# A change to a kernel

A Trainium2 kernel in raw Bass. Each change is traced through the code before it is run; then its result is given, and at the end why.

## The inputs

From the reference program:

~~~python
kernel_name = 'mk_decoder_preln_d1_seqx_r2_c53a22'
~~~

The reference program's inputs, by name, type and shape:

~~~text
x: float32 [8, 224, 512]
ctx_1024: float32 [8, 750, 512]
mask_BxS2_bk0: bool [8, 750]
L0_attn_qkv_w: float32 [768, 512]
L0_attn_qkv_alpha: float32 [768, 1]
L0_attn_bias_q: float32 [1, 16, 1, 1]
L0_attn_bias_k: float32 [1, 16, 1, 1]
L0_attn_q_alpha: float32 [1, 16, 1, 1]
L0_attn_q_zp: float32 [1, 16, 1, 1]
L0_attn_k_alpha: float32 [1, 16, 1, 1]
L0_attn_k_zp: float32 [1, 16, 1, 1]
L0_attn_v_alpha: float32 [1, 16, 1, 1]
L0_attn_v_zp: float32 [1, 16, 1, 1]
L0_attn_attn_alpha: float32 [1, 16, 1, 1]
L0_attn_attn_zp: float32 [1, 16, 1, 1]
L0_attn_proj_w: float32 [512, 256]
L0_attn_proj_b: float32 [512]
L0_attn_proj_alpha: float32 [512, 1]
L0_xattn_Wq: float32 [512, 32]
L0_xattn_bq: float32 [32]
L0_xattn_Wk: float32 [512, 32]
L0_xattn_bk: float32 [32]
L0_xattn_Wv: float32 [512, 32]
L0_xattn_bv: float32 [32]
L0_xattn_Wout: float32 [512, 512]
L0_xattn_bout: float32 [512]
L0_ffn_gamma: float32 [512]
L0_ffn_beta: float32 [512]
L0_ffn_Wr: float32 [512, 8]
L0_ffn_br: float32 [8]
L0_ffn_W1: float32 [8, 512, 2048]
L0_ffn_b1: float32 [8, 2048]
L0_ffn_W2: float32 [8, 2048, 512]
L0_ffn_b2: float32 [8, 512]
~~~

## The kernel

This version passes the check below. Parts that the changes do not touch are left out, as marked.

~~~python
from contextlib import ExitStack
import concourse.bass as bass
from concourse import mybir
F32 = mybir.dt.float32
F16 = mybir.dt.float16
BF16 = mybir.dt.bfloat16
I32 = mybir.dt.int32
U32 = mybir.dt.uint32
U8 = mybir.dt.uint8
ALU = mybir.AluOpType
ACT = mybir.ActivationFunctionType
AX = mybir.AxisListType
EPS_LN = 1e-5
EPS_SIGMA = 1e-8
MAGIC = 12582912.0
Q4 = (-8.0, 7.0)
Q8 = (-128.0, 127.0)
MASKED = -1e-32
class Uses:
    def __init__(self, order):
        self.bank, self.nth, self.per_batch = {}, {}, {}
        for name, bank in order:
            self.bank[name] = bank
            self.nth[name] = self.per_batch.get(bank, 0)
            self.per_batch[bank] = self.nth[name] + 1
    def before(self, name, n):
        return n * self.per_batch[self.bank[name]] + self.nth[name]
    def upto(self, name, n):
        return n * self.per_batch[self.bank[name]] + self.nth[name] + 1
def decoder_layer(nc, A, out, scr):
    BATCH, SEQ, DIM = A["x"].shape
    CTX = A["ctx"].shape[1]
    O3 = A["qkv_w"].shape[0]
    CH = O3 // 3
    HEADS = A["q_alpha"].shape[1]
    HD = CH // HEADS
    PT = SEQ // 2
    TILES = BATCH * 2
    C4 = DIM // 128
    OC = O3 // 128
    XD = A["Wq"].shape[1]
    XREP = DIM // XD
    KC = 6
    KT = CTX // KC
    EXPERTS, _, FF = A["W1"].shape
    SCALE = float(HD) ** -0.5
    INV_SQRT_DIM = float(DIM) ** -0.5
    assert PT == 112 and KT == 125 and DIM == 512 and HD == 16 and XD == 32 and EXPERTS == 8
    SLOT = 128
    PICKS = 2 * BATCH * SEQ
    FFN_TILES = PICKS // SLOT + EXPERTS
    FC = FF // 128
    PIECE = C4 * 128 + DIM
    NSTAGE = 2
    EACH = 2
    ATT = 16
    STEPS = ATT + 8
    SRING, PRING = 2, 3
    CTXT_AT = {0: 0, 1: 1, 4: 2, 8: 3, 10: 4, 11: 5}
    KV_AT = {12: 0, 14: 1}
    KVN_AT, COV_AT = 16, 18
    XT_AT = {2: 0, 3: 1}
    QKV_AT = {5: 0, 6: 1, 7: 2}
    CLIP_AT, VN_AT = 8, 9
    SPLIT_AT = {9: 0, 20: 1}
    EARLY = EACH * (BATCH - 2)
# ... lines 67 to 82 left out
    U = Uses(order)
    with ExitStack() as ctx:
        def sb(name, shape, dt):
            return ctx.enter_context(nc.sbuf_tensor(name, shape, dt))
        def sem(name):
            return ctx.enter_context(nc.semaphore(name))
        B = [ctx.enter_context(nc.psum_tensor(f"bank{i}", [128, 512], F32)) for i in range(8)]
# ... lines 90 to 123 left out
        betab = sb("betab", [PT, DIM], F32)
# ... lines 125 to 138 left out
        w_exp = sb("w_exp", [128, 2, 2, FC, PIECE], F16)
        zeros16 = w_exp[:, 0, 0, 0, :]
        stage = sb("stage", [128, NSTAGE, PIECE], F32)
        pick = sb("pick", [PT, TILES, 2, EXPERTS], F32)
        score = sb("score", [PT, TILES, 2], F32)
        WORK_WORDS = 9220
        class Region:
            def __init__(self, whole):
                self.whole, self.at = whole, 0
            def take(self, parts, n, dt=F32):
                words = n if dt in (F32, I32, U32) else (n + 1) // 2
                t = self.whole[0:parts, self.at:self.at + words]
                self.at += words
                assert self.at <= self.whole.shape[1], self.at
                return t if dt == F32 else t.bitcast(dt)
        lent = Region(w_exp[:, 1].rearrange("p a f n -> p (a f n)").bitcast(F32))
# ... lines 155 to 161 left out
        raw_at, q_at = lent.at, KC * DIM
# ... lines 163 to 165 left out
        x2n = lent.take(PT, 2 * DIM).rearrange("p (j c) -> p j c", j=2)
# ... lines 167 to 170 left out
        own = Region(work[:, :])
        kvN = own.take(KT, KC * (2 * XD + 1)).rearrange("p (k d) -> p k d", k=KC)
        xpb = own.take(PT, 2 * DIM).rearrange("p (j c) -> p j c", j=2)
        x1s = [own.take(PT, 2 * DIM).rearrange("p (j c) -> p j c", j=2) for _ in range(2)]
        x2 = own.take(PT, 2 * DIM).rearrange("p (j c) -> p j c", j=2)
# ... lines 176 to 180 left out
        def tokens_last(region):
            return region.take(128, 2 * SEQ, F16).rearrange("p (o t) -> p o t", o=2)
        def tokens_first(region):
            return region.take(PT, 2 * CH, F16).rearrange("p (j c) -> p j c", j=2)
# ... lines 185 to 218 left out
        prep = Region(lent.whole[:, raw_at:])
# ... lines 220 to 225 left out
        ffn = Region(work[:, :])
# ... lines 227 to 249 left out
        NOUT = 2
        fin = Region(work[:, :])
# ... lines 252 to 256 left out
        coefT = stage[0:2 * EXPERTS].rearrange("p s n -> p (s n)")[:, 0:TILES * PT].rearrange("p (t n) -> p t n", t=TILES)
        coef = sb("coef", [PT, TILES, 2 * EXPERTS], F32)
        ssum = sb("ssum", [PT, TILES], F32)
        pos = sb("pos", [PT, TILES, 2], U32)
        zero_at = sb("zero_at", [EXPERTS, 1], U32)
        tile_tab = sb("tile_tab", [1, EXPERTS + 1], I32)
        expert_of = sb("expert_of", [1, FFN_TILES], I32)
        b1T = sb("b1T", [128, EXPERTS * FC], F32)
        xs_back = lent.whole[0:PT, 0:TILES * DIM].bitcast(F16).rearrange("p (t c) -> p t c", t=TILES)
        print("left", nc.sbuf_bytes_remaining, own.at, ffn.at, fin.at, lent.at, raw_at, q_at, prep.at)
        loaded = sem("loaded")
        consts = sem("consts")
        prep_v = sem("prep_v")
        prep_p = sem("prep_p")
        ctx_loaded = sem("ctx_loaded")
        x_loaded = sem("x_loaded")
        stats = [sem(f"stats{k}") for k in range(4)]
        eps_added = [sem(f"eps_added{k}") for k in range(4)]
        rstd_ready = [sem(f"rstd_ready{k}") for k in range(4)]
        normed = [sem(f"normed{k}") for k in range(4)]
# ... lines 277 to 283 left out
        ra_ready = sem("ra_ready")
        affine_done = sem("affine_done")
        p_ready = sem("p_ready")
        av_done = sem("av_done")
        x1_ready = sem("x1_ready")
        x1b_ready = sem("x1b_ready")
        sg_ready = sem("sg_ready")
        diag_ready = sem("diag_ready")
        res_ready = sem("res_ready")
        gam_ready = sem("gam_ready")
        xn4_ready = sem("xn4_ready")
        xsh_ready = sem("xsh_ready")
        xs_ready = sem("xs_ready")
        res_stored = sem("res_stored")
        xs_stored = sem("xs_stored")
        mlg_ready = sem("mlg_ready")
        pe_ready = sem("pe_ready")
        picked = sem("picked")
        va = sem("va")
        vb = sem("vb")
        xr_loaded = sem("xr_loaded")
        zero_filled = sem("zero_filled")
        piece_loaded = [sem(f"piece_loaded{k}") for k in range(NSTAGE)]
        high_done = sem("high_done")
        split_done = sem("split_done")
# ... lines 309 to 328 left out
        y_gathered = [sem(f"y_gathered{r}") for r in range(NOUT)]
        c_filled = sem("c_filled")
        c_drained = sem("c_drained")
        numbered = sem("numbered")
        route_filled = sem("route_filled")
        route = sem("route")
        out_stored = [sem(f"out_stored{r}") for r in range(NOUT)]
        vc = sem("vc")
        vx = sem("vx")
        VA_STEPS, VB_STEPS, VC_STEPS, VX_STEPS = 3, 2 * ATT, 11, 1
        PREP_V = 5
        CONSTS = 24
        block = ctx.enter_context(nc.Block())
        x_rows = A["x"].rearrange("b (j p) c -> p b j c", p=PT)
        ctx_rows = A["ctx"].rearrange("b (k p) c -> p b k c", p=KT)
        res_rows = scr["res"].rearrange("(b j p) c -> p b j c", p=PT, j=2)
        xs_rows = scr["xs"].rearrange("(b j p) c -> p b j c", p=PT, j=2)
        xs_all = scr["xs"].rearrange("(t p) c -> p t c", p=PT)
        res_all = scr["res"].rearrange("(t p) c -> p t c", p=PT)
# ... lines 348 to 352 left out
        def load_piece(sp, e, f, k):
            sp.dma_start(stage[:, k, 0:C4 * 128].rearrange("p (e f c m) -> p e f c m", e=1, f=1, c=C4),
                         w1_all[:, bass.ds(e, 1), bass.ds(f, 1)]).then_inc(piece_loaded[k], 16)
            sp.dma_start(stage[:, k, C4 * 128:PIECE].unsqueeze(1).unsqueeze(1),
                         w2_all[:, bass.ds(e, 1), bass.ds(f, 1)]).then_inc(piece_loaded[k], 16)
        def row(name):
            v = A[name]
            return v.rearrange("c u -> u c") if len(v.shape) == 2 else v.rearrange("(u c) -> u c", u=1)
        def col(name):
            return A[name].rearrange("(c u) -> c u", u=1)
        def over(v, parts):
            return v.to_broadcast([parts, v.shape[1]])
        def wait_apart(eng, *waits):
            waits = [(s, eng.to_reg(value)) for s, value in waits]
            eng.wait_ge(loaded, LOADED)
            for s, value in waits:
                eng.wait_ge(s, value)
# ... lines 370 to 387 left out
            (wq2[:, :, :], A["Wq"].rearrange("(c p) d -> p c d", p=128)),
            (bq2[:, :], col("bq")),
            (wr[:, :, :], A["Wr"].rearrange("(c p) e -> p c e", p=128)),
        ]
        for i, name in enumerate(("q_alpha", "q_zp", "k_alpha", "k_zp", "v_alpha", "v_zp", "bias_q", "bias_k")):
            loads.append((headp[:, i:i + 1], A[name].rearrange("a h b c -> h (a b c)")))
        for i, name in enumerate(("attn_alpha", "attn_zp", "v_alpha", "q_alpha", "k_alpha")):
            loads.append((rowp[:, i, :], over(A[name].rearrange(by_head), PT)))
        LOADED = 16 * len(loads)
        def pipeline(eng, early, late, context, cross, project):
            def batch(n, b, first=False, last=False):
                for q in range(STEPS + 1):
                    if q < STEPS:
                        early(q, n, b)
                    if q > 0:
                        context(q - 1, n, b)
                        if not first:
                            cross(q - 1, n - 1, 1 - b)
                        if not last:
                            project(q - 1, n + 1, 1 - b)
                    if q < STEPS:
                        late(q, n, b)
            for q in range(STEPS):
                project(q, 0, 0)
            batch(0, 0, first=True)
            with eng.Fori(0, (BATCH - 2) // 2) as m:
                batch(2 * m + 1, 1)
                batch(2 * m + 2, 0)
            batch(BATCH - 1, 1, last=True)
            for q in range(STEPS):
                cross(q, BATCH - 1, 1)
        @block.sync
        def _(sp):
# ... lines 421 to 423 left out
            def load_x(n):
                sp.dma_start(x_in.unsqueeze(1), x_rows[:, bass.ds(n, 1)]).then_inc(x_loaded, 16)
            def load_ctx(n):
                sp.dma_start(ctx_in.unsqueeze(1), ctx_rows[:, bass.ds(n, 1)]).then_inc(ctx_loaded, 16)
            def load_residual(n):
                sp.dma_start(xpb.unsqueeze(1), x_rows[:, bass.ds(n, 1)]).then_inc(xr_loaded, 16)
            def store_batch(n, b):
                sp.wait_ge(res_ready, n + 1)
                sp.dma_start(res_rows[:, bass.ds(n, 1)], x1s[b].unsqueeze(1)).then_inc(res_stored, 16)
                sp.wait_ge(xs_ready, n + 1)
                sp.dma_start(xs_rows[:, bass.ds(n, 1)], xs.unsqueeze(1)).then_inc(xs_stored, 16)
            def load_early(i):
                for k in range(EACH):
                    sp.wait_ge(split_done, i)
                    load_piece(sp, 0, i + k, k)
            def batch(n, b, more_x=True, more=True, before=True):
                if more_x:
                    sp.wait_ge(normed[0], n + 2)
                    load_x(n + 2)
                if more:
                    last = ("ctxT", KC - 1)
                    sp.wait_ge(filled[U.bank[last]], U.upto(last, n))
                    load_ctx(n + 1)
                if before:
                    if more:
                        load_early(EACH * (n - 1))
                    store_batch(n - 1, 1 - b)
                if more:
                    sp.wait_ge(x1_ready, 2 * (n + 1))
                    load_residual(n + 1)
            load_x(0)
            load_ctx(0)
            load_residual(0)
            sp.wait_ge(consts, CONSTS)
            sp.dma_start(xg_all, zeros16.unsqueeze(1).to_broadcast([SLOT, FFN_TILES + 2, 2 * DIM])).then_inc(zero_filled, 16)
            sp.wait_ge(normed[0], 1)
            load_x(1)
            batch(0, 0, before=False)
# ... lines 462 to 468 left out
            for i in range(EARLY, FC, EACH):
                load_early(i)
            sp.wait_ge(res_stored, 16 * BATCH)
            sp.wait_ge(xs_stored, 16 * BATCH)
            sp.wait_ge(picked, BATCH)
            sp.dma_start(xs_back, xs_all).then_inc(back_loaded, 16)
            sp.dma_start(b1raw, A["b1"].rearrange("e (f p) -> (e f) p", p=128)).then_inc(b1_loaded, 16)
            with sp.Fori(1, EXPERTS) as e:
                with sp.Fori(0, FC // NSTAGE) as i:
                    for k in range(NSTAGE):
                        sp.wait_ge(split_done, e * FC + i * NSTAGE + k - (NSTAGE - 1))
                        load_piece(sp, e, i * NSTAGE + k, k)
            sp.wait_ge(y_stored, 16 * FFN_TILES)
            sp.dma_start(crow[EXPERTS:2 * EXPERTS, :], A["b2"]).then_inc(b2_loaded, 16)
            with sp.Fori(0, TILES // NOUT) as i:
                for r in range(NOUT):
                    sp.wait_ge(c_drained, NOUT * i)
                    sp.dma_start(rs[:, r:r + 1], res_all[:, bass.ds(NOUT * i + r, 1)]).then_inc(res_loaded[r], 16)
                for r in range(NOUT):
                    sp.wait_ge(c_drained, NOUT * i + r + 1)
                    sp.dma_start(out_all[:, bass.ds(NOUT * i + r, 1)], oo[:, r:r + 1]).then_inc(out_stored[r], 16)
            for r in range(NOUT):
                sp.wait_ge(out_stored[r], 16 * TILES // NOUT)
        @block.gpsimd
        def _(pool):
# ... lines 494 to 522 left out
                pool.wait_ge(consts, 19 + a)
            g.tensor_copy(ident16[:, :], ident[:, :]).then_inc(consts, 1)
            g.memset(zeros16, 0.0).then_inc(consts, 1)
            pool.wait_ge(loaded, LOADED)
            def rstd_of(k, n):
                wait_apart(pool, (stats[k], n + 1))
                g.tensor_scalar(ve[:, k], mv[:, k, :, 1], EPS_LN, None, ALU.add).then_inc(eps_added[k], 1)
                pool.wait_ge(eps_added[k], n + 1)
                g.tensor_tensor(rstd[:, k], ve[:, k], powm[0:PT, :], ALU.pow).then_inc(rstd_ready[k], 1)
            def split_piece(w, f, k, i):
                f = bass.ds(f, 1)
                pool.wait_ge(piece_loaded[k], 32 * i + 32)
                g.tensor_scalar(w[:, 0, f, :], stage[:, k:k + 1, :], 1.0, 0.0, ALU.mult, ALU.add).then_inc(high_done, 1)
                pool.wait_ge(high_done, NSTAGE * i + k + 1)
                g.tensor_tensor(w[:, 1, f, :], stage[:, k:k + 1, :], w[:, 0, f, :], ALU.subtract).then_inc(split_done, 1)
            def more(n):
                return not isinstance(n, int) or n < BATCH - 2
            def project(q, n, b):
                if q == 0:
                    rstd_of(0, n)
            def context(q, n, b):
                pass
            def early(q, n, b):
                if q == 1:
                    pool.wait_ge(xr_loaded, 16 * (n + 1))
                    for j in range(2):
                        last = g.tensor_tensor(xpb[:, j], xpb[:, j], projb[:, :], ALU.add)
                    last.then_inc(xpb_ready, 1)
                if q in (15, 23):
# ... lines 552 to 555 left out
                    j = q // 8 - 1
                    g.tensor_tensor(x1s[b][:, j], x1s[b][:, j], xpb[:, j], ALU.add).then_inc(x1_ready, 1)
            def late(q, n, b):
                q -= 1
                if 0 <= q < ATT:
                    if q >= PRING:
                        u = ("pt", q - PRING)
                        pool.wait_ge(filled[U.bank[u]], U.upto(u, n))
                    wait_apart(pool, (ra_ready, n * ATT + q + 1))
                    for h in range(2):
                        H = 2 * (q % 8) + h
                        last = g.tensor_scalar(Pb[0:PT, q % PRING, h], Eb[0:PT, q % PRING, h],
                                               ra[:, q, h:h + 1], zH[:, H:H + 1], ALU.mult, ALU.add)
                    last.then_inc(affine_done, 1)
            def cross(q, n, b):
                if q == 0:
                    rstd_of(1, n)
                if q == 1:
                    pool.wait_ge(x1_ready, 2 * (n + 1))
                    for j in range(2):
                        last = g.tensor_tensor(x2[:, j], x1s[b][:, j], boutb[:, :], ALU.add)
                    last.then_inc(x1b_ready, 1)
                if q == 6:
                    pool.wait_ge(drained[U.bank["var"]], U.upto("var", n))
                    g.tensor_tensor(sg, vr, powh[0:PT, :], ALU.pow).then_inc(sg_ready, 1)
                if q == 16:
                    rstd_of(2, n)
                if q == 17:
                    pool.wait_ge(normed[2], n + 1)
                    for j in range(2):
                        last = g.tensor_tensor(x1s[b][:, j], x2[:, j], x2n[:, j], ALU.add)
                    last.then_inc(res_ready, 1)
                    rstd_of(3, n)
                if q == 18:
                    pool.wait_ge(gam_ready, n + 1)
                    for j in range(2):
                        last = g.tensor_tensor(x2n[:, j], x2n[:, j], betab[:, :], ALU.add)
                    last.then_inc(xn4_ready, 1)
                if q in SPLIT_AT and more(n):
                    k = SPLIT_AT[q]
                    if k == 0:
                        pool.wait_ge(zero_filled, 16)
                    split_piece(w_exp[:, 0], EACH * n + k, k, n)
            pipeline(pool, early, late, context, cross, project)
            for i in range(EARLY, FC):
                split_piece(w_exp[:, 0], i, i % NSTAGE, i // NSTAGE)
            pool.wait_ge(picked, BATCH)
            g.iota(tile_no, pattern=[[1, FFN_TILES], [0, EXPERTS - 1]], base=0, channel_multiplier=0,
                   allow_small_or_imprecise_dtypes=True).then_inc(numbered, 1)
            pool.wait_ge(zero_filled, 16)
            pool.wait_ge(back_loaded, 16)
            pool.wait_ge(routed, 1)
            for i in range(TILES):
                for k in range(2):
                    g.indirect_dma_start(scr["xg"], bass.IndirectOffsetOnAxis(ap=pos[:, i, k:k + 1], axis=0),
                                         xs_back[:, i], None).then_inc(scattered, 16)
            pool.wait_ge(scattered, 32 * TILES)
            def split_expert(e, place, first):
                if not first:
                    done = pool.value_load(tile_tab[0:1, bass.ds(e - 1, 1)], min_val=0, max_val=FFN_TILES)
                    wait_apart(pool, (y_filled, done))
                with pool.Fori(0, FC // NSTAGE) as i:
                    for k in range(NSTAGE):
                        split_piece(w_exp[:, place], NSTAGE * i + k, k, e * (FC // NSTAGE) + i)
            split_expert(1, 1, True)
            with pool.Fori(1, EXPERTS // 2) as m:
                for place in range(2):
                    split_expert(2 * m + place, place, False)
            pool.wait_ge(y_stored, 16 * FFN_TILES)
            g.indirect_dma_start(crow[0:EXPERTS, :], None, scr["y"],
                                 bass.IndirectOffsetOnAxis(ap=zero_at[:, :], axis=0)).then_inc(crow_loaded, 16)
            for i in range(TILES):
                r = i % NOUT
                if i >= NOUT:
                    pool.wait_ge(c_drained, i - NOUT + 1)
                for k, y in ((0, y0), (1, y1)):
                    g.indirect_dma_start(y[:, r], None, scr["y"],
                                         bass.IndirectOffsetOnAxis(ap=pos[:, i, k:k + 1], axis=0)).then_inc(y_gathered[r], 16)
        @block.scalar
        def _(act):
            s = nc.scalar
            act.wait_ge(loaded, LOADED)
            act.wait_ge(prep_v, PREP_V)
            def open_(u, n):
                act.wait_ge(filled[U.bank[u]], U.upto(u, n))
                return B[U.bank[u]]
            def copy_out(u, n, dst, src):
                act.wait_ge(filled[U.bank[u]], U.upto(u, n))
                s.activation(dst, src, ACT.Copy).then_inc(drained[U.bank[u]], 1)
            def project(q, n, b):
                if q in XT_AT:
                    j = XT_AT[q]
                    bank = open_(("xT", j), n)
                    s.activation(xh[:, :, j * PT:(j + 1) * PT], bank[:, 0:4 * PT].rearrange("p (c t) -> p c t", c=C4),
                                 ACT.Copy).then_inc(xh_ready, 1)
                if q in QKV_AT:
                    p = QKV_AT[q]
                    bank = open_(("qkv", p), n)
                    for o in (2 * p, 2 * p + 1):
                        last = s.activation(uq[:, o], bank[:, o % 2 * SEQ:(o % 2 + 1) * SEQ], ACT.Identity,
                                            bias=biasB[:, o:o + 1], scale=scaleA[:, o:o + 1])
                    last.then_inc(drained[7], 1)
                if q == VN_AT:
                    copy_out("vN", n, vNs[b], B[7][0:PT, 0:CH].bitcast(F16).rearrange("p (j c) -> p j c", j=2))
            def context(q, n, b):
                if q in CTXT_AT and CTXT_AT[q] % 2 == 0:
                    k = CTXT_AT[q]
                    copy_out(("ctxT", k), n, ctxT[:, :, k * KT:(k + 1) * KT],
                             B[6][:, 0:4 * KT].rearrange("p (c t) -> p c t", c=C4))
                if q in KV_AT:
                    h = KV_AT[q]
                    bank = open_(("kv", h), n)
                    s.activation(kvT[:, h * CTX // 2:(h + 1) * CTX // 2], bank[0:2 * XD, 0:CTX // 2], ACT.Identity,
                                 bias=bkv[:, 0:1], accum_out=ksum[:, h:h + 1]).then_inc(drained[6], 1)
                if q == KVN_AT:
                    copy_out("kvN", n, kvN[:, :, 0:2 * XD], B[6][0:KT, 0:KC * 2 * XD].rearrange("p (k d) -> p k d", k=KC))
            def early(q, n, b):
                if 4 <= q < ATT + 4 and q % 2 == 0:
                    u = ("pt", q - 4)
                    if q - 4 >= PRING:
                        act.wait_ge(av_done, n * ATT + q - 4 - PRING + 1)
                    bank = open_(u, n)
                    s.activation(ptb[:, (q - 4) % PRING].rearrange("p k h t -> p (k h t)"), bank[0:PT, 0:4 * PT],
                                 ACT.Identity, bias=nmagic[0:PT, 0:1]).then_inc(drained[U.bank[u]], 1)
                if q in (14, 22):
                    copy_out(("oT", q // 8 - 1), n, oT, B[3][:, 0:2 * PT].rearrange("p (c t) -> p c t", c=2))
            def late(q, n, b):
                if q < ATT:
                    u = ("s", q)
                    act.wait_ge(nb_ready, n * ATT + q + 1)
                    if q >= PRING:
                        act.wait_ge(affine_done, n * ATT + q - PRING + 1)
                    bank = open_(u, n)
                    for h in range(2):
                        H = 2 * (q % 8) + h
                        last = s.activation(Eb[0:PT, q % PRING, h], bank[0:PT, h * SEQ:(h + 1) * SEQ], ACT.Exp,
                                            bias=nb[:, q, h:h + 1], scale=cH[:, H:H + 1],
                                            accum_out=sums[:, q, h:h + 1])
                    last.then_inc(drained[U.bank[u]], 1)
            def cross(q, n, b):
                if q == 2:
                    copy_out(("x2T", 0), n, x2T[:, :, 0:PT], B[5][:, 0:4 * PT].rearrange("p (c t) -> p c t", c=C4))
                if q == 4:
                    bank = open_("q2", n)
                    s.activation(q2, bank[0:XD, 0:SEQ], ACT.Identity, bias=bq2[:, 0:1]).then_inc(drained[5], 1)
                if q == 8:
                    copy_out("qn", n, qn, B[5][0:XD, 0:SEQ])
                if 9 <= q < 12:
                    a = q - 9
                    bank = open_(("st", a), n)
                    for k in (2 * a, 2 * a + 1):
                        last = s.activation(E2[0:KT, k], bank[0:KT, k % 2 * SEQ:(k % 2 + 1) * SEQ], ACT.Exp,
                                            bias=mbias[:, bass.ds(n * KC + k, 1)])
                    last.then_inc(drained[5], 1)
                if q == 13:
                    copy_out("hT", n, hdT, B[5][0:XD, 0:SEQ])
                if q == 19:
                    copy_out(("x4T", 0), n, x2T[:, :, 0:PT], B[5][:, 0:4 * PT].rearrange("p (c t) -> p c t", c=C4))
                    act.wait_ge(xs_stored, 16 * n)
                    for j in range(2):
                        last = s.activation(xs[:, j, 0:DIM], x2n[:, j], ACT.Copy)
                    last.then_inc(xsh_ready, 1)
                if q == 23:
                    act.wait_ge(mlg_ready, n + 1)
                    for j in range(2):
                        last = s.activation(pe8[:, j], lg[:, j], ACT.Exp, bias=mlg[:, j:j + 1],
                                            accum_out=psum8[:, j:j + 1])
                    last.then_inc(pe_ready, 1)
            pipeline(act, early, late, context, cross, project)
            act.wait_ge(scattered, 32 * TILES)
            act.wait_ge(zero_filled, 16)
            def load_xg(i):
                act.dma_start(xg.unsqueeze(1), xg_all[:, bass.ds(i, 1)]).then_inc(xg_loaded, 16)
            load_xg(0)
            act.wait_ge(xT_filled, 1)
            load_xg(1)
            with act.Fori(0, FFN_TILES) as i:
                e = act.value_load(expert_of[0:1, bass.ds(i, 1)], min_val=0, max_val=EXPERTS - 1)
                for g in range(4):
                    act.wait_ge(h_filled, 4 * i + g + 1)
                    act.wait_ge(hs_ready, 4 * i + max(g - 1, 0))
                    for f in range(4):
                        last = s.activation(h32[:, g % 2, f * 128:(f + 1) * 128], B[g][:, f * 128:(f + 1) * 128], ACT.Relu,
                                            bias=b1T[:, bass.ds(e * FC + 4 * g + f, 1)])
                    last.then_inc(relu_done, 1)
                act.wait_ge(xT_filled, i + 2)
                load_xg(i + 2)
                act.wait_ge(y_drained, i + 1)
                act.dma_start(y_all[:, bass.ds(i, 1)], ysb.unsqueeze(1)).then_inc(y_stored, 16)
            act.wait_ge(y_stored, 16 * FFN_TILES)
            act.wait_ge(xg_loaded, 16 * (FFN_TILES + 2))
            for i in range(4):
                act.wait_ge(coef_filled, i + 1)
                s.activation(coefT[:, 4 * i:4 * i + 4], B[i][0:2 * EXPERTS, 0:4 * PT].rearrange("p (t n) -> p t n", t=4),
                             ACT.Copy).then_inc(coefT_ready, 1)
        @block.tensor
        def _(pe):
            t = nc.tensor
            def close(mm, u):
                mm.then_inc(filled[U.bank[u]], 1)
            def open_(u, n):
                pe.wait_ge(drained[U.bank[u]], U.before(u, n))
                return B[U.bank[u]]
            pe.wait_ge(loaded, LOADED)
# ... lines 760 to 763 left out
            pe.wait_ge(prep_v, 1)
            t.transpose(B[1][0:KT, 0:BATCH * KC], maskf[:, :], ident[0:BATCH * KC, 0:BATCH * KC]).then_inc(prep_p, 1)
            for c in range(DIM // 128):
                last = t.matmul(B[2][0:XD, :], sel32[:, :], wout_raw[:, c], start=(c == 0), stop=(c == DIM // 128 - 1))
# ... lines 768 to 780 left out
            def project(q, n, b):
                if q in XT_AT:
                    j = XT_AT[q]
                    if j == 0:
                        pe.wait_ge(normed[0], n + 1)
                    bank = open_(("xT", j), n)
                    for c in range(C4):
                        last = t.transpose(bank[:, c * PT:(c + 1) * PT], xn[:, j, c * 128:(c + 1) * 128], ident[0:PT, 0:PT])
                    close(last, ("xT", j))
                if q in QKV_AT:
                    p = QKV_AT[q]
                    bank = open_(("qkv", p), n)
                    for o in (2 * p, 2 * p + 1):
                        for c in range(C4):
                            for part in (xh, xl):
                                last = t.matmul(bank[:, o % 2 * SEQ:(o % 2 + 1) * SEQ], wT[:, c, o * 128:(o + 1) * 128],
                                                part[:, c], start=(c == 0 and part is xh), stop=(c == C4 - 1 and part is xl))
                    close(last, ("qkv", p))
                if q == VN_AT:
                    pe.wait_ge(qkv_ready, n + 1)
                    bank = open_("vN", n)
                    for j in range(2):
                        for o in range(2):
                            last = t.transpose(bank[0:PT, :].bitcast(F16)[:, j * CH + o * 128:j * CH + (o + 1) * 128],
                                               vTs[b][:, o, j * PT:(j + 1) * PT], ident16[:, :])
                    close(last, "vN")
            def context(q, n, b):
# ... lines 808 to 823 left out
                if q == KVN_AT:
                    wait_apart(pe, (drained[6], U.before("kvN", n)), (kvc_ready, n + 1))
                    for k in range(KC):
                        last = t.transpose(B[6][0:KT, k * 2 * XD:(k + 1) * 2 * XD], kvT[:, k * KT:(k + 1) * KT],
# ... lines 828 to 834 left out
            def early(q, n, b):
                pass
            def late(q, n, b):
# ... lines 838 to 855 left out
                if 4 <= q < ATT + 4:
# ... lines 857 to 863 left out
                    for h in range(2):
                        H = 2 * (r % 8) + h
# ... lines 866 to 967 left out
            def transpose_xg(i):
                pe.wait_ge(xg_loaded, 16 * (i + 1))
                pe.wait_ge(xT_ready, i)
                for c in range(8):
                    last = t.transpose(B[4][:, :].bitcast(F16)[:, c * 128:(c + 1) * 128], xg[:, c * 128:(c + 1) * 128], ident16[:, :])
                last.then_inc(xT_filled, 1)
# ... lines 974 to 1009 left out
        def _(dve):
            v = nc.vector
            class Chain:
                def __init__(self, s, n, per_batch):
                    self.s, self.base, self.k = s, n * per_batch, 0
                def __call__(self, ins, plain=False):
                    self.k += 1
                    ins.then_inc(self.s, 1)
                    if plain:
                        wait_apart(dve, (self.s, self.base + self.k))
                    else:
                        dve.wait_ge(self.s, self.base + self.k)
            prep = sem("prep_chain")
            chained = [0]
            def link(ins):
                chained[0] += 1
                ins.then_inc(prep, 1)
                dve.wait_ge(prep, chained[0])
# ... lines 1028 to 1073 left out
            def stats_of(k, n, link, src):
                for j in range(2):
                    last = v.bn_stats(st6[:, k, j], src[:, j])
                link(last, plain=True)
                for j in range(2):
                    last = v.bn_aggr(mv[:, k, j], st6[:, k, j])
                last.then_inc(stats[k], 1)
            def norm(k, n, dst, src):
                dve.wait_ge(rstd_ready[k], n + 1)
                for j in range(2):
                    last = v.tensor_scalar(dst[:, j], src[:, j], mv[:, k, j, 0:1], rstd[:, k, j:j + 1],
                                           ALU.subtract, ALU.mult)
                last.then_inc(normed[k], 1)
            def open_(u, n):
                dve.wait_ge(filled[U.bank[u]], U.upto(u, n))
                return B[U.bank[u]]
            chains = {}
            def project(q, n, b):
                if q == 0:
                    chains["va"] = Chain(va, n, VA_STEPS)
                    dve.wait_ge(x_loaded, 16 * (n + 1))
                    stats_of(0, n, chains["va"], x_in)
                link = chains["va"]
                if q == 1:
                    norm(0, n, xn, x_in)
                if q in XT_AT:
                    j = XT_AT[q]
                    dve.wait_ge(xh_ready, 2 * n + j + 1)
                    t = slice(j * PT, (j + 1) * PT)
                    v.tensor_tensor(xl[:, :, t], B[7][:, 0:4 * PT].rearrange("p (c t) -> p c t", c=C4), xh[:, :, t],
                                    ALU.subtract).then_inc(drained[7], 1)
                if q == CLIP_AT:
                    dve.wait_ge(drained[7], U.upto(("qkv", 2), n))
                    link(v.tensor_scalar(uq, uq, Q4[0], Q4[1], ALU.max, ALU.min))
                    link(v.tensor_scalar(uq, uq, MAGIC, -MAGIC, ALU.add, ALU.add))
                    for o in range(2):
                        for e, dst in enumerate((qes[b], qos[b])):
                            v.tensor_scalar(dst[:, o], uq[:, o], zpc[:, o:o + 1], parity[:, e:e + 1], ALU.subtract, ALU.mult)
                        v.tensor_scalar(kTs[b][:, o], uq[:, 2 + o], zpc[:, 2 + o:3 + o], None, ALU.subtract)
                        last = v.tensor_scalar(vTs[b][:, o], uq[:, 4 + o], zpc[:, 4 + o:5 + o], None, ALU.subtract)
                    last.then_inc(qkv_ready, 1)
                if q == VN_AT + 1:
                    dve.wait_ge(drained[7], U.upto("vN", n))
                    for j in range(2):
                        last = v.tensor_tensor(vzs[b][:, j].rearrange("p (h d) -> p h d", d=HD),
                                               vNs[b][:, j].rearrange("p (h d) -> p h d", d=HD),
                                               nzH[:, :].unsqueeze(2).to_broadcast([PT, HEADS, HD]), ALU.mult)
                    last.then_inc(vz_ready, 1)
                    assert link.k == VA_STEPS, link.k
            def context(q, n, b):
                if q in CTXT_AT and CTXT_AT[q] % 2 == 1:
                    k = CTXT_AT[q]
                    bank = open_(("ctxT", k), n)
                    v.tensor_copy(ctxT[:, :, k * KT:(k + 1) * KT],
                                  bank[:, 0:4 * KT].rearrange("p (c t) -> p c t", c=C4)).then_inc(drained[6], 1)
                if q == KVN_AT - 1:
                    dve.wait_ge(drained[6], U.upto(("kv", 1), n))
                    Chain(vx, n, VX_STEPS)(v.scalar_tensor_tensor(kshift, ksum[:, 0:1], ksum[:, 1:2], kneg[:, :], ALU.add, ALU.mult))
                    v.tensor_scalar(kvT, kvT, kshift[:, 0:1], None, ALU.add).then_inc(kvc_ready, 1)
                if q == COV_AT:
                    v.tensor_copy(covC, open_("C", n)[0:XD, 0:XD]).then_inc(drained[6], 1)
            def early(q, n, b):
                if q == 0:
                    chains["vb"] = Chain(vb, n, VB_STEPS)
                if 4 <= q < ATT + 4 and q % 2 == 1:
                    u = ("pt", q - 4)
                    if q - 4 >= PRING:
                        dve.wait_ge(av_done, n * ATT + q - 4 - PRING + 1)
                    bank = open_(u, n)
                    v.tensor_scalar(ptb[:, (q - 4) % PRING].rearrange("p k h t -> p (k h t)"), bank[0:PT, 0:4 * PT],
                                    -MAGIC, None, ALU.add).then_inc(drained[U.bank[u]], 1)
                if 2 <= q < ATT + 2:
                    dve.wait_ge(affine_done, n * ATT + q - 2 + 1)
                    P = Pb[0:PT, (q - 2) % PRING]
                    v.tensor_scalar(P, P, MAGIC + Q8[0], MAGIC + Q8[1], ALU.max, ALU.min).then_inc(p_ready, 1)
# ... lines 1149 to 1154 left out
                if q in (15, 23):
                    j = q // 8 - 1
                    bank = open_(("pj", j), n)
                    if not (isinstance(n, int) and n == 0):
                        dve.wait_ge(res_stored, 16 * (n - 1))
                    v.tensor_tensor(x1s[b][:, j], bank[0:PT, :], palpha[:, :], ALU.mult).then_inc(drained[2], 1)
            def late(q, n, b):
                link = chains["vb"]
                if 1 <= q < ATT + 1:
                    H = slice(2 * ((q - 1) % 8), 2 * ((q - 1) % 8) + 2)
# ... lines 1165 to 1168 left out
                if q < ATT:
                    bank = open_(("s", q), n)
                    H = slice(2 * (q % 8), 2 * (q % 8) + 2)
# ... lines 1172 to 1175 left out
            def cross(q, n, b):
# ... lines 1177 to 1207 left out
                if q in (14, 15):
# ... lines 1209 to 1211 left out
                    bank = open_(("wo", j), n)
                    v.tensor_tensor(x2[:, j], bank[0:PT, :], x2[:, j], ALU.add).then_inc(drained[5], 1)
                if q == 16:
                    dve.wait_ge(drained[5], U.upto(("wo", 1), n))
                    stats_of(2, n, link, x2)
                if q == 17:
                    norm(2, n, x2n, x2)
                    dve.wait_ge(normed[2], n + 1)
                    stats_of(3, n, link, x2n)
                if q == 18:
                    dve.wait_ge(res_ready, n + 1)
                    norm(3, n, x2n, x2n)
                    dve.wait_ge(normed[3], n + 1)
                    for j in range(2):
                        last = v.tensor_tensor(x2n[:, j], x2n[:, j], gammab[:, :], ALU.mult)
                    last.then_inc(gam_ready, 1)
                if q == 20:
                    v.tensor_copy(x2T[:, :, PT:SEQ], open_(("x4T", 1), n)[:, 0:4 * PT].rearrange("p (c t) -> p c t", c=C4))\
                        .then_inc(drained[5], 1)
                    dve.wait_ge(xsh_ready, n + 1)
                    for j in range(2):
                        last = v.tensor_tensor(xs[:, j, DIM:2 * DIM], x2n[:, j], xs[:, j, 0:DIM], ALU.subtract)
                    last.then_inc(xs_ready, 1)
                if q == 22:
                    v.tensor_tensor(lg, open_("lg", n)[0:PT, 0:2 * EXPERTS].rearrange("p (j e) -> p j e", j=2),
# ... lines 1237 to 1261 left out
            def link(ins, plain=False):
                routing[0] += 1
                ins.then_inc(route, 1)
                if plain:
                    wait_apart(dve, (route, routing[0]))
                else:
                    dve.wait_ge(route, routing[0])
            dve.wait_ge(picked, BATCH)
            dve.wait_ge(xs_stored, 16 * BATCH)
            dve.wait_ge(res_stored, 16 * BATCH)
            m3 = marks.rearrange("p (t e) -> p t e", t=TILES)
            v.tensor_tensor(m3, pick[:, :, 0, :], pick[:, :, 1, :], ALU.add).then_inc(marked, 1)
# ... lines 1274 to 1320 left out
            def drain_xT(i):
                dve.wait_ge(xT_filled, i + 1)
                v.tensor_copy(xgT, B[4][:, :].bitcast(F16).rearrange("p (c t) -> p c t", c=8)).then_inc(xT_ready, 1)
            drain_xT(0)
            with dve.Fori(0, FFN_TILES) as i:
                for g in range(4):
# ... lines 1327 to 1331 left out
                    dve.wait_ge(hh_ready, 4 * i + g + 1)
                    v.tensor_tensor(hTl[:, fs], h, hTh[:, fs], ALU.subtract).then_inc(hs_ready, 1)
                drain_xT(i + 1)
                dve.wait_ge(y_filled, i + 1)
# ... lines 1336 to 1347 left out
_INS = {
# ... lines 1349 to 1359 left out
def kernel(**inputs):
# ... lines 1361 to 1366 left out
    for short, name in _INS.items():
        a = _np.ascontiguousarray(inputs[name])
        arrays[f"in_{short}_dram"] = a
        args[short] = nc.dram_tensor(f"in_{short}_dram", a.shape, _mybir.dt.from_np(a.dtype), kind="ExternalInput").ap()
# ... lines 1371 to 1379 left out
    scr = {k: nc.dram_tensor(f"scr_{k}", shape, dt, kind="Internal").ap() for k, (shape, dt) in scratch.items()}
    out = nc.dram_tensor("out_0_dram", (tokens, dim), _mybir.dt.float32, kind="ExternalOutput").ap()
# ... lines 1382 to 1385 left out
~~~

## The check

Each version is built for the chip and then run in the instruction-level simulator with its race detector on. The run must end, and the outputs must be finite and agree with the reference within bounds. A version can fail by a data race, a semaphore race, a deadlock, NaN or inf, wrong values, a read of memory that it has not written, or a refusal by the build. The simulator fills memory that was never written with NaN and refuses most reads of bytes that still belong to an earlier tile. The race detector takes semaphore waits and drains, with what follows from them, as order. Queue order serves between TensorE's matmuls and transposes, except in the row-tile case below; on another engine it does not order a compute instruction's write after an earlier compute instruction's read, whatever the distance. It also counts as data races, when nothing orders them, two engines on one PSUM bank and 32-partition quadrant, reads included; two matmuls from different row tiles of one tiling mode into one bank and quadrant; and two Pool instructions in which different Q7 cores both read or both write the same 16 partitions, the cores being counted from each operand's start partition. A wait on an engine's compute instruction covers its earlier compute instructions. Most reads of SBUF or PSUM bytes last written under another tensor's name are refused, padding included.

## Change 1, to the kernel above

~~~diff
--- before.py
+++ after.py
@@ -290,7 +290,6 @@
         sg_ready = sem("sg_ready")
         diag_ready = sem("diag_ready")
         res_ready = sem("res_ready")
-        gam_ready = sem("gam_ready")
         xn4_ready = sem("xn4_ready")
         xsh_ready = sem("xsh_ready")
         xs_ready = sem("xs_ready")
@@ -335,7 +334,7 @@
         out_stored = [sem(f"out_stored{r}") for r in range(NOUT)]
         vc = sem("vc")
         vx = sem("vx")
-        VA_STEPS, VB_STEPS, VC_STEPS, VX_STEPS = 3, 2 * ATT, 11, 1
+        VA_STEPS, VB_STEPS, VC_STEPS, VX_STEPS = 3, 2 * ATT, 12, 1
         PREP_V = 5
         CONSTS = 24
         block = ctx.enter_context(nc.Block())
@@ -394,6 +393,8 @@
         for i, name in enumerate(("attn_alpha", "attn_zp", "v_alpha", "q_alpha", "k_alpha")):
             loads.append((rowp[:, i, :], over(A[name].rearrange(by_head), PT)))
         LOADED = 16 * len(loads)
+        def splits(n):
+            return not isinstance(n, int) or n < BATCH - 2
         def pipeline(eng, early, late, context, cross, project):
             def batch(n, b, first=False, last=False):
                 for q in range(STEPS + 1):
@@ -529,14 +530,12 @@
                 g.tensor_scalar(ve[:, k], mv[:, k, :, 1], EPS_LN, None, ALU.add).then_inc(eps_added[k], 1)
                 pool.wait_ge(eps_added[k], n + 1)
                 g.tensor_tensor(rstd[:, k], ve[:, k], powm[0:PT, :], ALU.pow).then_inc(rstd_ready[k], 1)
-            def split_piece(w, f, k, i):
-                f = bass.ds(f, 1)
+            def split_piece(w, f, i):
+                k = f % NSTAGE
                 pool.wait_ge(piece_loaded[k], 32 * i + 32)
-                g.tensor_scalar(w[:, 0, f, :], stage[:, k:k + 1, :], 1.0, 0.0, ALU.mult, ALU.add).then_inc(high_done, 1)
+                g.tensor_scalar(w[:, 0, f, :], stage[:, k, :], 1.0, 0.0, ALU.mult, ALU.add).then_inc(high_done, 1)
                 pool.wait_ge(high_done, NSTAGE * i + k + 1)
-                g.tensor_tensor(w[:, 1, f, :], stage[:, k:k + 1, :], w[:, 0, f, :], ALU.subtract).then_inc(split_done, 1)
-            def more(n):
-                return not isinstance(n, int) or n < BATCH - 2
+                g.tensor_tensor(w[:, 1, f, :], stage[:, k, :], w[:, 0, f, :], ALU.subtract).then_inc(split_done, 1)
             def project(q, n, b):
                 if q == 0:
                     rstd_of(0, n)
@@ -581,24 +580,16 @@
                 if q == 16:
                     rstd_of(2, n)
                 if q == 17:
-                    pool.wait_ge(normed[2], n + 1)
-                    for j in range(2):
-                        last = g.tensor_tensor(x1s[b][:, j], x2[:, j], x2n[:, j], ALU.add)
-                    last.then_inc(res_ready, 1)
                     rstd_of(3, n)
-                if q == 18:
-                    pool.wait_ge(gam_ready, n + 1)
-                    for j in range(2):
-                        last = g.tensor_tensor(x2n[:, j], x2n[:, j], betab[:, :], ALU.add)
-                    last.then_inc(xn4_ready, 1)
-                if q in SPLIT_AT and more(n):
+                if q in SPLIT_AT and splits(n):
                     k = SPLIT_AT[q]
-                    if k == 0:
-                        pool.wait_ge(zero_filled, 16)
-                    split_piece(w_exp[:, 0], EACH * n + k, k, n)
+                    f = bass.ds(EACH * n + k, 1)
+                    wait_apart(pool, (high_done, EACH * n + k + 1))
+                    g.tensor_tensor(w_exp[:, 0, 1, f, :], stage[:, k:k + 1, :], w_exp[:, 0, 0, f, :],
+                                    ALU.subtract).then_inc(split_done, 1)
             pipeline(pool, early, late, context, cross, project)
             for i in range(EARLY, FC):
-                split_piece(w_exp[:, 0], i, i % NSTAGE, i // NSTAGE)
+                split_piece(w_exp[:, 0], i, i // NSTAGE)
             pool.wait_ge(picked, BATCH)
             g.iota(tile_no, pattern=[[1, FFN_TILES], [0, EXPERTS - 1]], base=0, channel_multiplier=0,
                    allow_small_or_imprecise_dtypes=True).then_inc(numbered, 1)
@@ -614,9 +605,8 @@
                 if not first:
                     done = pool.value_load(tile_tab[0:1, bass.ds(e - 1, 1)], min_val=0, max_val=FFN_TILES)
                     wait_apart(pool, (y_filled, done))
-                with pool.Fori(0, FC // NSTAGE) as i:
-                    for k in range(NSTAGE):
-                        split_piece(w_exp[:, place], NSTAGE * i + k, k, e * (FC // NSTAGE) + i)
+                for f in range(FC):
+                    split_piece(w_exp[:, place], f, e * (FC // NSTAGE) + f // NSTAGE)
             split_expert(1, 1, True)
             with pool.Fori(1, EXPERTS // 2) as m:
                 for place in range(2):
@@ -693,6 +683,13 @@
                                             accum_out=sums[:, q, h:h + 1])
                     last.then_inc(drained[U.bank[u]], 1)
             def cross(q, n, b):
+                if q in SPLIT_AT and splits(n):
+                    k = SPLIT_AT[q]
+                    if k == 0:
+                        act.wait_ge(zero_filled, 16)
+                    act.wait_ge(piece_loaded[k], 32 * (n + 1))
+                    s.activation(w_exp[:, 0, 0, bass.ds(EACH * n + k, 1), :], stage[:, k:k + 1, :], ACT.Copy)\
+                        .then_inc(high_done, 1)
                 if q == 2:
                     copy_out(("x2T", 0), n, x2T[:, :, 0:PT], B[5][:, 0:4 * PT].rearrange("p (c t) -> p c t", c=C4))
                 if q == 4:
@@ -1218,13 +1215,18 @@
                     norm(2, n, x2n, x2)
                     dve.wait_ge(normed[2], n + 1)
                     stats_of(3, n, link, x2n)
+                    for j in range(2):
+                        last = v.tensor_tensor(x1s[b][:, j], x2[:, j], x2n[:, j], ALU.add)
+                    last.then_inc(res_ready, 1)
                 if q == 18:
-                    dve.wait_ge(res_ready, n + 1)
                     norm(3, n, x2n, x2n)
                     dve.wait_ge(normed[3], n + 1)
                     for j in range(2):
                         last = v.tensor_tensor(x2n[:, j], x2n[:, j], gammab[:, :], ALU.mult)
-                    last.then_inc(gam_ready, 1)
+                    link(last)
+                    for j in range(2):
+                        last = v.tensor_tensor(x2n[:, j], x2n[:, j], betab[:, :], ALU.add)
+                    last.then_inc(xn4_ready, 1)
                 if q == 20:
                     v.tensor_copy(x2T[:, :, PT:SEQ], open_(("x4T", 1), n)[:, 0:4 * PT].rearrange("p (c t) -> p c t", c=C4))\
                         .then_inc(drained[5], 1)
~~~

### Trace

1. The diff, in order.
 - `gam_ready` is removed, and `VC_STEPS` goes from 11 to 12.
 - `splits(n)` is added at kernel level and replaces Pool's `more(n)`.
 - `split_piece` takes a Python `f`, derives `k = f % NSTAGE`, and uses 2-D views of `stage` and `w_exp`.
 - Pool `cross` q=17 loses the `x1s` add and its `normed[2]` wait. Pool q=18 loses the `betab` add and its `gam_ready` wait.
 - Pool's early split keeps only the subtract, after a `high_done` wait.
 - The tail loop and `split_expert` call the new signature, and the inner `Fori` is unrolled.
 - ACT `cross` makes the high half with an ACTIVATE Copy that increments `high_done`.
 - DVE q=17 gains the `x1s` add with `res_ready`. DVE q=18 loses `dve.wait_ge(res_ready, n + 1)` and gains `link(last)`, the `betab` add and `xn4_ready`.

2. Does `VC_STEPS` match? One `link(last)` is added in `cross`. The chain's creation is in left-out lines of `cross`, but `link` there is the one used by `stats_of(2, n, link, x2)`. One more step per batch makes 11 into 12. The count agrees.

3. Can `high_done` be met by different increments? For n=0, ACT q=9 raises it to 1 and q=20 to 2; Pool waits for 1 and 2. For n=1 the values are 3 and 4. `splits` stops the early splits at n = BATCH-3, leaving the count at EARLY. In the tail, f=EARLY gives `NSTAGE * i + k + 1` = EARLY+1, incremented by Pool itself, after Pool has already waited for EARLY. Each wait needs all earlier increments, so no semaphore race arises.

4. Is the ACT copy safe on its buffers? It writes `w_exp[:, 0, 0, bass.ds(EACH * n + k, 1), :]`, shape [128,1,PIECE], from `stage[:, k:k + 1, :]`, the same shape: F32 in SBUF to F16 in SBUF, which is legal for ScalarE. `act.wait_ge(zero_filled, 16)` puts the first write after the DMA that reads `zeros16`. `act.wait_ge(piece_loaded[k], 32 * (n + 1))` covers both load halves, 16 each. SP reloads `stage` after `split_done`; Pool's subtract raises that after waiting on ACT's `high_done`, so ACT's read is covered as well.

5. Could this deadlock? In batch n+1, SP calls `load_early(EACH * n)`, which waits `split_done` >= EACH*n: 0 for the first, 2 for the second. ACT's copy in cross(9, n) needs those loads and `zero_filled`, and Pool's subtract needs ACT's copy. No printed wait leads back from SP's load to these splits.

6. `split_piece` with static `f`: for e=1, f=0 and FC//NSTAGE = FC/2, i = FC/2, so the wait is `32 * i + 32` on `piece_loaded[0]`, the value the old loop had at its first trip. For f=1, k=1 and i is unchanged. The last, f=FC-1, gives i = e*FC/2 + FC/2 - 1. All match the old sequence. The 2-D operands have equal shapes [128, PIECE].

7. The DVE `x1s` add: are its inputs ready? `norm(2, n, x2n, x2)` writes `x2n` and raises `normed[2]`, and `dve.wait_ge(normed[2], n + 1)` follows. `x2` was completed at q=14 and 15 and waited for at q=16 by `drained[5]` up to ("wo", 1). Both reads are ordered. For the target, SP stores `x1s[b]` after `res_ready`, which the second add raises, and the next `pj` drain waits for `res_stored`. The next write of `x2` by Pool, at cross(1, n+1), follows `x1_ready` of batch n+1, whose second half comes from early(23), after DVE's cross(17, n). The operands start at partition 0 and the output is F32, so the instruction is legal.

8. What went with the removed `dve.wait_ge(res_ready, n + 1)`? The add reads `x2n[:, j]`. The next DVE writer of `x2n` is `norm(3, n, x2n, x2n)` at q=18, whose first instruction overwrites `x2n[:, 0]` and whose second overwrites `x2n[:, 1]`. Formerly Pool's reads were closed by the `res_ready` wait. The question is whether any remaining wait covers the DVE adds.

9. Waits on DVE between the add and `norm(3)`, in the last `cross` run (n = BATCH-1), where only `cross(q, BATCH - 1, 1)` is called: q=17 ends with the add, then q=18 begins with `norm`, whose `dve.wait_ge(rstd_ready[k], n + 1)` has k=3. `rstd_ready[3]` comes from Pool's `rstd_of(3, n)`, which waits `(stats[k], n + 1)`. `stats[3]` is raised by the last `bn_aggr`. In the code, the adds come after `stats_of(3, n, link, x2n)`, so they are issued after that `bn_aggr`. A wait on `bn_aggr` covers instructions before it and not the two adds behind it. Nothing in this chain includes them.

10. In the first cross, n=0 inside batch 1, other calls lie between. At pipeline q=18, after cross(17), DVE has `project(17)`, which does nothing, and `late(18)`, whose printed guards `1 <= q < ATT + 1` and `q < ATT` exclude 18. At q=19, `early(19)` waits `av_done` and `filled` for ("pt", 15), and `context(18)` waits `filled` for "C". These wait on TensorE work, and no printed line makes that work wait on a DVE instruction behind the adds or on `res_ready`. The only printed waiter on `res_ready` is SP's `store_batch`. Part of `early` and of TensorE's code is left out, so step 9 is the firmer case: the pair there is closed only by a wait too early by two instructions.

11. Does DVE's own queue settle it? The check says queue order on an engine other than TensorE does not order a write after an earlier read, whatever the distance. The Trainium skill, on the Vector engine, describes the DRAIN after each op as a start-to-start gap and not a data-visibility fence. So the read of `x2n[:, 0]` and `x2n[:, 1]` by the adds and the write by `norm(3)` have no order the detector accepts.

12. Remaining places in q=18: `norm(3)` is followed by `dve.wait_ge(normed[3], n + 1)`, then the `gammab` multiply in place, then `link(last)`, which waits for both multiplies before the `betab` add. `xn4_ready` is raised on the second `betab` add, which covers the first. The q=20 subtract reads `x2n` after `filled` of ("x4T", 1); TensorE's wait for that is left out, though `xn4_ready` is the semaphore kept for it. Dropping Pool's `normed[2]` wait removes only an order for the moved add.

13. Weighing: values are likely right in execution order, and counts, shapes and semaphores close. The one fault is the missing order between the moved adds' reads of `x2n` and the write by `norm(3)`, certain on every schedule because no wait covers the adds. The forecast is a data race, reported on `x2n` in SBUF between two VectorE instructions.

Verdict before the run: it fails with a data race (chance of passing: 8 in 100).

### Result

The version deadlocked.

~~~text
DeadlockException: Deadlock detected!
simulate(): machine quiescent with 18 timeline(s) still parked — deadlock:
  Core 0: ACT waits for SP, SP waits for PE, PE waits for ACT.
  The program has branches, so an instruction said to be still to come may never run.
  Core 0: ACT is stuck at I-8643 (FusedRegOps, just before kernel.py:691): piece_loaded0 (Sem166) is 0 and must be >= 32. SP I-133 (DMACopy, kernel.py:353) would add 16, but comes 4 instructions after I-8567, where SP is stuck; 13 more instructions would add to it.
  Core 0: SP is stuck at I-8567 (FusedRegOps, just before kernel.py:428): filled6 (Sem106) is 15 and must be >= 16. PE I-3455 (Matmult, kernel.py:811) adds 1 on each pass of its loop, and PE is stuck in that loop at I-3768; 29 more instructions would add to it.
  Core 0: PE is stuck at I-3768 (Matmult, kernel.py:922): drained5 (Sem113) is 6 and must be >= 7. ACT I-2000 (Activation, kernel.py:634) adds 1 on each pass of its loop, and ACT is stuck in that
~~~

## Trying a fix

ACT waits in `cross(9, 0)` for `piece_loaded[0]` >= 32. SP would load that piece in `load_early(0)`, but in its `batch(1)` it first waits for `filled[6]` >= 16, which is `("ctxT", 5)` of batch 1. PE fills that one only at context q=11, and is stuck earlier on `drained[5]` >= 7, a drain that ACT owes. The message is cut there. Moving the high half, and so the piece wait, from Pool to ACT closed this loop, which step 5 missed. SP has to issue the loads before its context wait; moving them keeps the ACT copy. Steps 8 to 11 also hold: the `x1s` adds read `x2n` behind the `bn_aggr` whose `stats[3]` leads to `norm(3)`. Issuing the adds before `stats_of(3)` puts them under that wait with no new count.

~~~diff
--- before.py
+++ after.py
@@ -442,4 +442,6 @@
                     sp.wait_ge(normed[0], n + 2)
                     load_x(n + 2)
+                if before and more:
+                    load_early(EACH * (n - 1))
                 if more:
                     last = ("ctxT", KC - 1)
@@ -447,6 +449,4 @@
                     load_ctx(n + 1)
                 if before:
-                    if more:
-                        load_early(EACH * (n - 1))
                     store_batch(n - 1, 1 - b)
                 if more:
@@ -1215,8 +1215,8 @@
                     norm(2, n, x2n, x2)
                     dve.wait_ge(normed[2], n + 1)
-                    stats_of(3, n, link, x2n)
                     for j in range(2):
                         last = v.tensor_tensor(x1s[b][:, j], x2[:, j], x2n[:, j], ALU.add)
                     last.then_inc(res_ready, 1)
+                    stats_of(3, n, link, x2n)
                 if q == 18:
                     norm(3, n, x2n, x2n)
~~~

The loads now wait only for `split_done` of earlier batches, which Pool raises before the `x1_ready` that SP has already passed, so ACT gets its piece without PE moving first. The chain link inside `stats_of(3)` covers the adds before `norm(3)` writes `x2n`. No count or space changes. The risk is an earlier user of `stage` in left-out preparation code, or another race that the deadlock hid; a pass is likely. Chance of passing: 80 in 100.

The patched version passed the check.

The run confirms that the deadlock is gone and shows no race; the patched version was not run on a chip. Hunks 1 and 2 cure the fault and keep ACT's copy; SP gives up starting `load_ctx(n + 1)` ahead of the two pieces. Hunk 3 was not run alone, and the failing run reported no race, so "Steps 8 to 11 also hold" is not shown by a run; it rests on the printed lines and the check's rule. "The loads now wait only for `split_done`" and "without PE moving first" say too much. SP still passes `sp.wait_ge(normed[0], n + 2)` first, and DVE raises that at project(1, n + 1), behind its reads of the first `s` fills, which PE makes. That stands ahead of cross(9, n - 1), so it needs nothing that ACT does behind the piece wait.

## Why change 1 failed

An in-order queue cannot pass a wait whose producer needs that queue's later work. ACT's new wait stands at the top of `cross`, ahead of its own `st` drain at the same q; that this drain is the one PE lacks is likely, since PE's cross lines are left out.

Before the change SP had the same order of waits, but only Pool stood at the piece wait. ACT could pass cross(9, 0) and drain `st` with Pool still held there. Since that version passed, PE did reach context(11).

The semaphores alone close the cycle, so a chip would hang too (not run).

The trace in hindsight. Step 5 failed: "No printed wait leads back from SP's load to these splits." It checked only `split_done` inside `load_early`, not what SP passes first. `CTXT_AT = {... 11: 5}` against `SPLIT_AT = {9: 0, 20: 1}` shows ACT held at step 9 for a load that stands behind a fill due at step 11. The new wait was not followed down ACT's queue, where drains that PE needs stand behind it. Step 13's claim that the semaphores close, its "The one fault" and its forecast of a data race as the result fall with step 5.

Step 13 called the race on `x2n` "certain on every schedule". No run showed it: the failing run stopped before that `cross` reached q=17, and the patched version passed with the adds moved, which does not tell whether they had to be. Step 11 rests on the check's rule for a write after an earlier read; the Trainium skill's warning on the Vector engine that it adds concerns a read after a write. The semaphore counts of steps 3 and 6 hold.

To carry over. When a wait on a DMA moves to another engine, list every wait the issuing queue must pass before that DMA, and check that none needs, directly or through other engines, work the new engine does after its own wait.
